# A change to a kernel

A Trainium2 kernel in raw Bass. Each change is traced through the code before it is run; then its result is given, and at the end why.

## The inputs

From the reference program:

~~~python
kernel_name = 'mk_metaformer_d1_conv_nchw1024_r2_adc235'
~~~

The reference program's inputs, by name, type and shape:

~~~text
x: float32 [4, 512, 24, 24]
L0_conv_global_token: float32 [1, 1, 128]
L0_conv_in_proj_w: float32 [512, 128]
L0_conv_conv_w: float32 [256, 4]
L0_conv_conv_b: float32 [256]
L0_conv_x_proj_w: float32 [40, 256]
L0_conv_dt_proj_w: float32 [256, 8]
L0_conv_dt_proj_b: float32 [256]
L0_conv_A_log: float32 [256, 16]
L0_conv_D: float32 [256]
L0_conv_out_proj_w: float32 [128, 256]
L0_ffn_memory_tokens: float32 [256, 128, 512]
L0_ffn_memory_router: float32 [512, 256]
~~~

## The kernel

This version passes the check below. Parts that the changes do not touch are left out, as marked.

~~~python
from contextlib import ExitStack
import concourse.bass as bass
from concourse import mybir
from concourse.bass import ds
F32 = mybir.dt.float32
BF16 = mybir.dt.bfloat16
U32 = mybir.dt.uint32
ACT = mybir.ActivationFunctionType
ALU = mybir.AluOpType
P = 128
BATCH, DIM, HH, WW = 4, 512, 24, 24
Q = DIM // P
HALVES = 2
NS = 16
RANK = 8
TAPS = 4
HIST = TAPS - 1
ROWS = 4
CHUNKS = HH // ROWS
TOK = ROWS * WW
T = TOK * Q
UNITS = CHUNKS * BATCH
SLOT = HIST + T
TOPK = 8
MEM, MT = 256, 128
BC = 2 * NS
PARTS = 3
DTROW = PARTS * BC
XROWS = DTROW + RANK
XP_M = XROWS
NEG_LIMIT = -44.0
EPS_C, EPS_T = 1e-6, 1e-5
LOG_C, LOG_D, LOG_G, LOG_H = 0.34222454, 1.83313539, 0.33814541, 1.75319741 ** 2
POOL_STATES = (5, 7, 9, 11, 13, 15)
NPOOL = len(POOL_STATES)
NDVE = NS - NPOOL
HRING, MRING, CRING = 8, 4, 4
LAG = 3
GRP = 4
STAGES_PER_UNIT = NS + NPOOL
def dve_index(n):
    return sum(1 for m in range(n) if m not in POOL_STATES)
def pool_index(n):
    return POOL_STATES.index(n)
def staged(s):
    return [("C", (s + 1) % NS)], [("B", s + 3)] * (s + 3 in POOL_STATES)
def stage_index(kind, n):
    order = [("C", 0)] + [it for s in range(NS - 1) for part in staged(s) for it in part]
    return order.index((kind, n))
def build(nc, x, tok, w_in, conv_w, conv_b, xp_w, dt_w, dt_b, a_log, dvec, op_w, mem, router, out):
    ctx = ExitStack()
    with ctx:
        def sb(name, shape, dt=F32):
            return ctx.enter_context(nc.sbuf_tensor(name, shape, dt))
        def sem(name):
            return ctx.enter_context(nc.semaphore(name))
        X = sb("X", [P, UNITS * T])
        XN = sb("XN", [P, (UNITS + BATCH) * SLOT])
        CAR = sb("CAR", [P, (UNITS + BATCH) * NS * HALVES])
        SCAN = sb("SCAN", [P, (HRING + MRING) * HALVES * T])
        HB = SCAN[:, 0:HRING * HALVES * T].rearrange("p (r h t) -> p r h t", r=HRING, h=HALVES)
        M = SCAN[:, HRING * HALVES * T:].rearrange("p (r h t) -> p r h t", r=MRING, h=HALVES)
        UDT = sb("UDT", [P, 6 * HALVES * T])
        UDTv = UDT[:, :].rearrange("p (k r h t) -> p k r h t", k=3, r=2, h=HALVES)
        U, DT, DTU = (UDTv[:, k] for k in range(3))
        CS = sb("CS", [P, CRING, T])
        BS = sb("BS", [P, 2, T])
        XC = sb("XC", [P, Q, TOK]); SQ = sb("SQ", [P, Q, TOK])
        LNV = sb("LNV", [P, TOK]); RSTD = sb("RSTD", [P, TOK])
        XC2 = sb("XC2", [P, Q, TOK]); SQ2 = sb("SQ2", [P, Q, TOK])
        LNV2 = sb("LNV2", [P, TOK]); RSTD2 = sb("RSTD2", [P, TOK])
        SG = sb("SG", [P, HALVES, T])
        SGZ = sb("SGZ", [P, HALVES, T])
        SE = sb("SE", [P, HALVES, T])
        SR = sb("SR", [P, HALVES, T])
        SS = sb("SS", [P, HALVES, T])
        GZ = sb("GZ", [P, HALVES, T])
        VV = sb("VV", [P, HALVES, T])
        PT = sb("PT", [DTROW, 2, T], BF16)
        PART = sb("PART", [DTROW, T], BF16)
        LESS = sb("LESS", [DTROW, PARTS - 1])
        XDT = sb("XDT", [P, T])
        WT = sb("WT", [P, HALVES, TAPS, P])
        WZT = sb("WZT", [P, HALVES, P])
        XPT = sb("XPT", [P, HALVES, XP_M])
        DTW = sb("DTW", [P, HALVES, P])
        OPT = sb("OPT", [P, HALVES, P])
        DD = sb("DD", [P, HALVES, P])
        IDENT = sb("IDENT", [P, P]); MEANW = sb("MEANW", [P, P])
        SEL = sb("SEL", [DTROW, BC, P], BF16)
        A = sb("A", [P, HALVES, NS]); AE = sb("AE", [P, HALVES, NS])
        CB_ = sb("conv_bias", [P, HALVES]); DV = sb("DV", [P, HALVES])
        CW = sb("CW", [P, HALVES, TAPS])
        EPSC = sb("EPSC", [P, 1]); EPST = sb("EPST", [P, 1])
        LOGB = sb("LOGB", [P, 2])
        RW = sb("RW", [P, Q, MEM])
        WNAT = SCAN[:, 0:512].rearrange("p (k c) -> p k c", k=4)
        WSC = SCAN[:, 512:1536].rearrange("p (k c) -> p k c", k=8)
        OPNAT = SCAN[:, 1536:1792]
        XPNAT = SCAN[0:RANK + BC, 1792:2048]
        DTNAT = SCAN[:, 2048:2048 + 2 * (XROWS + 1)].rearrange("p (k c) -> p k c", k=2)
        TKC = SCAN[:, 2304:2305]
        TU = SCAN[:, 2306:2308]; TSG = SCAN[:, 2308:2310]; TUC = SCAN[:, 2310:2312]
        TL = SCAN[:, 2312:2314]; TR = SCAN[:, 2576:2578]; TS = SCAN[:, 2578:2580]; TDT = SCAN[:, 2314:2316]; TDU = SCAN[:, 2316:2318]
        UB = SCAN[:, 2320:2576].rearrange("p (k c) -> p k c", k=2)
        GR = 16
        G = SCAN[:, 0:GR * DIM].rearrange("p (r d) -> p r d", r=GR)
        WI = UDT[:, 0:BATCH * TOPK * P].rearrange("p (k t) -> p k t", t=P)
# ... lines 109 to 111 left out
        SCO = SCAN[0:BATCH, GR * DIM + 64:GR * DIM + 64 + MEM]
        TOP = SCAN[0:BATCH, GR * DIM + 320:GR * DIM + 328]
        NMX = SCAN[0:BATCH, GR * DIM + 328:GR * DIM + 329]
        WEX = SCAN[0:BATCH, GR * DIM + 336:GR * DIM + 344]
        WSUM = SCAN[0:BATCH, GR * DIM + 344:GR * DIM + 345]
        WRC = SCAN[0:BATCH, GR * DIM + 345:GR * DIM + 346]
        WNM = SCAN[0:BATCH, GR * DIM + 352:GR * DIM + 360]
        WDG = SCAN[0:BATCH, GR * DIM + 360:GR * DIM + 392].rearrange("p (b k) -> p b k", b=BATCH)
        WBC = SCAN[:, GR * DIM + 400:GR * DIM + 432]
        IDX = sb("IDX", [BATCH, TOPK], U32)
        ONE4 = sb("ONE4", [BATCH, P])
        Yp = ctx.enter_context(nc.psum_tensor("Yp", [P, HALVES, 512], F32))
        DA = ctx.enter_context(nc.psum_tensor("DA", [P, HALVES, 512], F32))
        BB = ctx.enter_context(nc.psum_tensor("BB", [P, 512], F32))
        ST = ctx.enter_context(nc.psum_tensor("ST", [P, 512], F32))
        PP = ctx.enter_context(nc.psum_tensor("PP", [P, HALVES, 512], F32))
        STAT = BB[:, 0:TOK]
        PPT = PP[:, :, 0:T]
# ... lines 130 to 135 left out
        mean_ready = sem("mean_ready"); xc_ready = sem("xc_ready"); sq_ready = sem("sq_ready")
        var_ready = sem("var_ready"); ln_done = sem("ln_done"); rstd_ready = sem("rstd_ready")
        xn_part = sem("xn_part"); xn_ready = sem("xn_ready")
        conv_ready = sem("conv_ready"); clamped = sem("clamped"); sg_chain = sem("sg_chain")
        sg_ready = sem("sg_ready"); u_ready = sem("u_ready"); xp_ready = sem("xp_ready")
        hi_ready = sem("hi_ready"); res_ready = sem("res_ready"); mid_ready = sem("mid_ready")
        parts_ready = sem("parts_ready"); dtp_ready = sem("dtp_ready"); sp_chain = sem("sp_chain")
        sq_e_ready = sem("sq_e_ready"); cr_ready = sem("cr_ready"); r2_ready = sem("r2_ready"); m1_done = sem("m1_done"); dt_ready = sem("dt_ready"); dtu_ready = sem("dtu_ready")
        b_ready = sem("b_ready"); dbu_dve = sem("dbu_dve"); dbu_pool = sem("dbu_pool")
        st_ready = sem("st_ready"); st_copied = sem("st_copied")
        da_ready = sem("da_ready"); scan_done = sem("scan_done"); car_saved = sem("car_saved")
        m_ready = sem("m_ready"); ysum_done = sem("ysum_done")
        z_ready = sem("z_ready"); z_clamped = sem("z_clamped"); sgz_chain = sem("sgz_chain")
        sgz_ready = sem("sgz_ready"); gz_ready = sem("gz_ready"); v_ready = sem("v_ready")
        op_ready = sem("op_ready"); x2_ready = sem("x2_ready")
        mean2_ready = sem("mean2_ready"); xc2_ready = sem("xc2_ready"); sq2_ready = sem("sq2_ready")
        var2_ready = sem("var2_ready"); ln2_done = sem("ln2_done"); rstd2_ready = sem("rstd2_ready")
# ... lines 153 to 156 left out
        N_WLOADS = 11
        block = ctx.enter_context(nc.Block())
        def unit_x(j):
            return X[:, ds(j * T, T)].rearrange("p (q t) -> p q t", q=Q)
        def unit_seq(j):
            return XN[:, ds(j * SLOT + HIST, T)]
        def by_row_parity(ap_qt, r1):
            return ap_qt[:, 2 * r1:2 * r1 + 2, :].rearrange("p r (h w) -> p h w r", w=WW)
        def seq_rows(ap_t, r1):
            return ap_t.rearrange("p (h r w s) -> p h r w s", h=ROWS, r=2, w=WW)[:, :, r1]
        def over_q(ap):
            return ap.unsqueeze(1).broadcast_to([P, Q, TOK])
        def over_halves(ap):
            return ap.unsqueeze(1).broadcast_to([P, HALVES, T])
        def positive(eng, s, v):
            if isinstance(v, int) and v <= 0:
                return
            assert isinstance(v, int) or v.min_val > 0
            eng.wait_ge(s, v)
        def run_units(eng, step, first_main=None):
            def unit(J, par, main=True, front=True, back=True, norm=True):
                prev = back
                for s in range(NS):
                    step(J, par, s, main, front, back, prev, norm)
            unit(-2, 0, main=False, front=False, back=False)
            unit(-1, 1, main=False, back=False)
            if first_main:
                first_main()
            unit(0, 0, back=False)
            unit(1, 1)
            with eng.Fori(1, (UNITS - 2) // 2) as i:
                unit(2 * i, 0)
                unit(2 * i + 1, 1)
            unit(UNITS - 2, 0, norm=False)
            unit(UNITS - 1, 1, front=False, norm=False)
            unit(UNITS, 0, main=False, front=False, norm=False)
# ... lines 193 to 217 left out
            def store(c, b, j):
                sp.wait_ge(out_ready, j + 1)
                sp.dma_start(ov[ds(c, 1), ds(b, 1)].rearrange("c b p q t -> (c b p) q t"),
                             unit_seq(j).rearrange("p (q t) -> p q t", q=Q)).then_inc(stored, 16)
# ... lines 222 to 240 left out
        def _(pool):
# ... lines 242 to 265 left out
            def step(J, par, s, main, front, back, prev, norm):
                f, k, g, N = J + 1, J - 1, J + 2, NS * J + s
                fp = kp = 1 - par
                if main and (s > 0 or prev) or (s == 0 and prev):
                    n1 = (s - 1) % NS
                    unit1 = J if s else J - 1
                    pool.wait_ge(scan_done, 2 * N)
                    pool.wait_ge(st_copied, STAGES_PER_UNIT * unit1 + stage_index("C", n1) + 1)
                    positive(pool, ysum_done, N - MRING)
                    pool.tensor_tensor(M[:, n1 % MRING], HB[:, n1 % HRING],
                                       over_halves(CS[:, n1 % CRING]), ALU.mult).then_inc(m_ready, 1)
                if main and s + 2 in POOL_STATES:
                    n2 = s + 2
                    pool.wait_ge(st_copied, STAGES_PER_UNIT * J + stage_index("B", n2) + 1)
                    pool.wait_ge(dtu_ready, J + 1)
                    pool.wait_ge(car_saved, 4 * BATCH + 4 * J + (n2 - HRING) // GRP + 1)
                    pool.tensor_tensor(HB[:, n2 % HRING], DTU[:, par], over_halves(BS[:, pool_index(n2) % 2]),
                                       ALU.mult).then_inc(dbu_pool, 1)
                if front and s == 10:
                    pool.wait_ge(sq_e_ready, f + 1)
                    pool.tensor_tensor(SE[:, :, :], SE[:, :, :], SR[:, :, :], ALU.mult).then_inc(cr_ready, 1)
                if back and s == 12:
                    pool.wait_ge(rstd2_ready, k + 1)
                    pool.tensor_tensor(XC2[:, :, :], XC2[:, :, :], over_q(RSTD2[:, :]), ALU.mult)\
                        .then_inc(xh2_done, 1)
                if back and s == 13:
                    pool.wait_ge(xh2_done, k + 1)
                    pool.tensor_tensor(unit_seq(k).rearrange("p (q t) -> p q t", q=Q), XC2[:, :, :], unit_x(k),
                                       ALU.add).then_inc(out_ready, 1)
                if front and s == 13:
                    pool.wait_ge(dt_ready, f + 1)
                    pool.tensor_tensor(DTU[:, fp], DT[:, fp], U[:, fp], ALU.mult).then_inc(dtu_ready, 1)
                if norm and s == 6:
                    pool.wait_ge(rstd_ready, g + 1)
                    for r1 in range(2):
                        pool.tensor_tensor(seq_rows(unit_seq(g), r1), by_row_parity(XC[:, :, :], r1),
                                           by_row_parity(over_q(RSTD[:, :]), r1), ALU.mult).then_inc(xn_part, 1)
                    pool.wait_ge(xn_part, 2 * (g + 1))
                    pool.tensor_copy(XN[:, ds((g + BATCH) * SLOT, HIST)],
                                     XN[:, ds(g * SLOT + T, HIST)]).then_inc(xn_ready, 1)
            run_units(pool, step)
        @block.scalar
        def _(act):
# ... lines 309 to 348 left out
            def decay(J, par, n, N, h):
                positive(act, scan_done, 2 * N - 1 + h)
                act.activation(DA[:, h, 0:T], DT[:, par, h], ACT.Exp, scale=A[:, h, n:n + 1])\
                    .then_inc(da_ready, 1)
            def step(J, par, s, main, front, back, prev, norm):
                f, k, g, N = J + 1, J - 1, J + 2, NS * J + s
                fp = kp = 1 - par
                if main:
# ... lines 357 to 360 left out
                    if s < NS - 1 or front:
# ... lines 362 to 364 left out
                        act.wait_ge(st_ready, STAGES_PER_UNIT * unit + stage_index("C", n1) + 1)
                        positive(act, m_ready, N + 2 - CRING)
                        act.activation(CS[:, n1 % CRING], ST[:, 0:T], ACT.Copy).then_inc(st_copied, 1)
                        decay(unit, upar, n1, N + 1, 1)
                    for _, n in staged(s)[1]:
                        act.wait_ge(st_ready, STAGES_PER_UNIT * J + stage_index("B", n) + 1)
                        positive(act, dbu_pool, NPOOL * J + pool_index(n) - 1)
                        act.activation(BS[:, pool_index(n) % 2], ST[:, 0:T], ACT.Copy).then_inc(st_copied, 1)
                if front and s == 4:
                    act.wait_ge(clamped, 2 * f + 2)
                    positive(act, u_ready, f)
                    act.activation(SG[:, :, :], PPT, ACT.Exp, scale=-1.0).then_inc(sg_chain, 1)
                    act.wait_ge(sg_chain, 2 * f + 1)
                    act.activation(SG[:, :, :], SG[:, :, :], ACT.Ln, bias=1.0).then_inc(sg_chain, 1)
                    act.wait_ge(sg_chain, 2 * f + 2)
                    act.activation(SG[:, :, :], SG[:, :, :], ACT.Exp, scale=-1.0).then_inc(sg_ready, 1)
                if front and s == 6:
# ... lines 382 to 385 left out
                if front and s == 7:
                    act.wait_ge(res_ready, f + 1)
                    act.activation(PART[:, :], PP[0:DTROW, 1, 0:T], ACT.Copy).then_inc(mid_ready, 1)
                if back and s == 10:
                    act.wait_ge(xc2_ready, k + 1)
                    act.activation(SQ2[:, :, :], XC2[:, :, :], ACT.Square).then_inc(sq2_ready, 1)
                if back and s == 11:
                    act.wait_ge(var2_ready, k + 1)
                    act.activation(LNV2[:, :], STAT, ACT.Ln, bias=EPST[:, 0:1]).then_inc(ln2_done, 1)
                    act.wait_ge(ln2_done, k + 1)
                    positive(act, out_ready, k)
                    act.activation(RSTD2[:, :], LNV2[:, :], ACT.Exp, scale=-0.5).then_inc(rstd2_ready, 1)
                if front and s == 9:
# ... lines 399 to 401 left out
                    act.wait_ge(sp_chain, 3 * f + 1)
# ... lines 403 to 406 left out
                    act.wait_ge(sp_chain, 3 * f + 3)
                    act.activation(SR[:, :, :], SR[:, :, :], ACT.Exp, scale=-1.0).then_inc(sq_e_ready, 1)
                if front and s == 11:
                    act.wait_ge(cr_ready, f + 1)
                    act.activation(SR[:, :, :], SE[:, :, :], ACT.Square, scale=1.0 / LOG_C).then_inc(r2_ready, 1)
                    act.wait_ge(r2_ready, 2 * f + 1)
                    act.activation(SS[:, :, :], SR[:, :, :], ACT.Square, bias=LOGB[:, 1:2]).then_inc(r2_ready, 1)
                if norm and s == 4:
# ... lines 415 to 417 left out
                if norm and s == 5:
# ... lines 419 to 423 left out
                if main and s == 14:
                    act.wait_ge(z_clamped, J + 1)
                    positive(act, gz_ready, J)
                    act.activation(SGZ[:, :, :], PPT, ACT.Exp, scale=-1.0).then_inc(sgz_chain, 1)
                    act.wait_ge(sgz_chain, 2 * J + 1)
                    act.activation(SGZ[:, :, :], SGZ[:, :, :], ACT.Ln, bias=1.0).then_inc(sgz_chain, 1)
                    act.wait_ge(sgz_chain, 2 * J + 2)
                    act.activation(SGZ[:, :, :], SGZ[:, :, :], ACT.Exp, scale=-1.0).then_inc(sgz_ready, 1)
            def first_main():
                act.wait_ge(dt_ready, 1)
                decay(0, 0, 0, 0, 0)
                act.wait_ge(st_ready, 1)
                act.activation(CS[:, 0], ST[:, 0:T], ACT.Copy).then_inc(st_copied, 1)
                decay(0, 0, 0, 0, 1)
# ... lines 438 to 447 left out
        def _(pe):
# ... lines 449 to 476 left out
            def spread_b(unit, par, n):
                before = NDVE * unit + dve_index(n)
                positive(pe, dbu_dve, before)
                pe.matmul(BB[:, 0:T], SEL[:, n], PT[:, par], start=True, stop=True).then_inc(b_ready, 1)
            def spread_c(unit, par, n):
                positive(pe, st_copied, STAGES_PER_UNIT * unit + stage_index("C", n))
                pe.matmul(ST[:, 0:T], SEL[:, NS + n], PT[:, par], start=True, stop=True).then_inc(st_ready, 1)
            def step(J, par, s, main, front, back, prev, norm):
                f, k, g, N = J + 1, J - 1, J + 2, NS * J + s
                fp = kp = 1 - par
                if main and (s < NS - 1 or front):
                    unit, upar = (J, par) if s < NS - 1 else (J + 1, 1 - par)
                    for _, n in staged(s)[0]:
                        spread_c(unit, upar, n)
# ... lines 491 to 502 left out
                if main:
                    for _, n in staged(s)[1]:
                        pe.wait_ge(st_copied, STAGES_PER_UNIT * J + stage_index("B", n))
                        pe.matmul(ST[:, 0:T], SEL[:, n], PT[:, par], start=True, stop=True).then_inc(st_ready, 1)
                    if norm and s == 4:
                        pe.wait_ge(xc_ready, g + 1)
                    if norm and s == 6:
                        pe.wait_ge(ln_done, g + 1)
                    if back and s == 10:
                        pe.wait_ge(xc2_ready, k + 1)
                    if back and s == 12:
                        pe.wait_ge(ln2_done, k + 1)
                    if s + 2 < NS and s + 2 not in POOL_STATES:
                        spread_b(J, par, s + 2)
                    elif s + 2 >= NS and front:
                        spread_b(J + 1, 1 - par, s + 2 - NS)
                if front and s in (1, 2):
                    h = s - 1
                    if h == 0:
                        pe.wait_ge(xn_ready, f + 1)
                        if main:
                            positive(pe, gz_ready, k + 1)
                    for tap in range(TAPS):
                        last = pe.matmul(PP[:, h, 0:T], WT[:, h, tap], XN[:, ds(f * SLOT + tap, T)],
                                         start=tap == 0, stop=tap == TAPS - 1)
                    last.then_inc(conv_ready, 1)
                if front and s == 6:
# ... lines 530 to 533 left out
                if back and s == 6:
                    pe.wait_ge(v_ready, k + 1)
                    if front:
                        pe.wait_ge(u_ready, f + 1)
# ... lines 538 to 540 left out
                if front and s == 9:
                    pe.wait_ge(hi_ready, f + 1)
                    pe.wait_ge(parts_ready, f + 1)
                    if back:
                        pe.wait_ge(x2_ready, k + 1)
                    for h in range(HALVES):
                        last = pe.matmul(PP[:, h, 0:T], DTW[DTROW:XROWS + 1, h], XDT[DTROW:XROWS + 1, :],
                                         start=True, stop=True, tile_position=(DTROW, 0))
                    last.then_inc(dtp_ready, 1)
                if main and (norm and s in (3, 5) or back and s in (9, 11)):
                    pe.wait_ge(dbu_dve, NDVE * J + dve_index(s + 2))
                if back and s == 9:
                    pe.wait_ge(x2_ready, k + 1)
                    for q in range(Q):
                        last = pe.matmul(STAT, MEANW[:, :], unit_x(k)[:, q], start=q == 0, stop=q == Q - 1)
                    last.then_inc(mean2_ready, 1)
                if back and s == 11:
                    pe.wait_ge(sq2_ready, k + 1)
                    for q in range(Q):
                        last = pe.matmul(STAT, MEANW[:, :], SQ2[:, q], start=q == 0, stop=q == Q - 1)
                    last.then_inc(var2_ready, 1)
                if norm and s == 3:
# ... lines 563 to 566 left out
                    positive(pe, ln_done, g)
# ... lines 568 to 570 left out
                if norm and s == 5:
# ... lines 572 to 575 left out
                if main and s == 13:
                    if front:
                        pe.wait_ge(dt_ready, f + 1)
                    else:
                        pe.wait_ge(x2_ready, k + 1)
                    for h in range(HALVES):
                        last = pe.matmul(PP[:, h, 0:T], WZT[:, h], unit_seq(J), start=True, stop=True)
                    last.then_inc(z_ready, 1)
            def first_main():
                pe.wait_ge(parts_ready, 1)
                pe.wait_ge(ln_done, 2)
                spread_b(0, 0, 0)
                spread_c(0, 0, 0)
                spread_b(0, 0, 1)
# ... lines 590 to 616 left out
        def _(dve):
# ... lines 618 to 661 left out
            def drive(unit, par, n, N):
                positive(dve, m_ready, N - HRING + 1)
                dve.wait_ge(b_ready, NDVE * unit + dve_index(n) + 1)
                dve.tensor_tensor(HB[:, n % HRING], DTU[:, par], over_halves(BB[:, 0:T]), ALU.mult)\
                    .then_inc(dbu_dve, 1)
            def step(J, par, s, main, front, back, prev, norm):
                f, k, g, N = J + 1, J - 1, J + 2, NS * J + s
                fp = kp = 1 - par
                if back and s == LAG:
# ... lines 671 to 697 left out
                if front and s in (2, 3):
                    h = s - 2
                    dve.wait_ge(conv_ready, 2 * f + h + 1)
                    dve.tensor_scalar(PP[:, h, 0:T], PP[:, h, 0:T], CB_[:, h:h + 1], NEG_LIMIT, ALU.add, ALU.max)\
                        .then_inc(clamped, 1)
                if front and s == 5:
                    dve.wait_ge(sg_ready, f + 1)
                    dve.tensor_tensor(U[:, fp], PPT, SG[:, :, :], ALU.mult).then_inc(u_ready, 1)
                if back and s == 7:
# ... lines 707 to 711 left out
                if front and s == 7:
                    dve.wait_ge(hi_ready, f + 1)
                    dve.scalar_tensor_tensor(out=PP[0:DTROW, 1, 0:T], in0=PART[:, :], scalar=LESS[:, 0:1],
                                             in1=PP[0:DTROW, 1, 0:T], op0=ALU.mult, op1=ALU.add)\
                        .then_inc(res_ready, 1)
                if back and s == 9:
                    dve.wait_ge(mean2_ready, k + 1)
                    positive(dve, out_ready, k)
                    dve.tensor_tensor(XC2[:, :, :], unit_x(k), over_q(STAT), ALU.subtract).then_inc(xc2_ready, 1)
                if front and s == 8:
# ... lines 722 to 725 left out
                if norm and s == 3:
                    dve.wait_ge(mean_ready, g + 1)
                    positive(dve, xn_ready, g)
                    dve.tensor_tensor(XC[:, :, :], unit_x(g), over_q(STAT), ALU.subtract).then_inc(xc_ready, 1)
                if front and s == 12:
# ... lines 731 to 733 left out
                    dve.wait_ge(r2_ready, 2 * f + 2)
# ... lines 735 to 737 left out
                    dve.wait_ge(m1_done, 2 * f + 2)
                    dve.scalar_tensor_tensor(out=DT[:, fp], in0=PPT, scalar=0.0, in1=SE[:, :, :],
                                             op0=ALU.max, op1=ALU.add).then_inc(dt_ready, 1)
                if main and s == 13:
                    dve.wait_ge(z_ready, J + 1)
                    dve.tensor_scalar(PPT, PPT, NEG_LIMIT, None, ALU.max).then_inc(z_clamped, 1)
                if main and s == 15:
                    dve.wait_ge(sgz_ready, J + 1)
                    positive(dve, v_ready, J)
                    dve.tensor_tensor(GZ[:, :, :], PPT, SGZ[:, :, :], ALU.mult).then_inc(gz_ready, 1)
            def first_main():
                dve.wait_ge(dtu_ready, 1)
                drive(0, 0, 0, 0)
# ... lines 751 to 785 left out
_NAMES = ["x", "L0_conv_global_token", "L0_conv_in_proj_w", "L0_conv_conv_w", "L0_conv_conv_b",
          "L0_conv_x_proj_w", "L0_conv_dt_proj_w", "L0_conv_dt_proj_b", "L0_conv_A_log", "L0_conv_D",
          "L0_conv_out_proj_w", "L0_ffn_memory_tokens", "L0_ffn_memory_router"]
def kernel(**inputs):
# ... lines 790 to 794 left out
    for name in _NAMES:
        a = np.ascontiguousarray(inputs[name])
        arrays[f"in_{name}"] = a
        args.append(nc.dram_tensor(f"in_{name}", a.shape, mybir.dt.from_np(a.dtype), kind="ExternalInput").ap())
    shape = inputs["x"].shape
    result = nc.dram_tensor("out_0", shape, F32, kind="ExternalOutput").ap()
# ... lines 801 to 804 left out
~~~

## The check

Each version is built for the chip and then run in the instruction-level simulator with its race detector on. The run must end, and the outputs must be finite and agree with the reference within bounds. A version can fail by a data race, a semaphore race, a deadlock, NaN or inf, wrong values, a read of memory that it has not written, or a refusal by the build. The simulator fills memory that was never written with NaN and refuses most reads of bytes that still belong to an earlier tile. The race detector takes semaphore waits and drains, with what follows from them, as order. Queue order serves between TensorE's matmuls and transposes, except in the row-tile case below; on another engine it does not order a compute instruction's write after an earlier compute instruction's read, whatever the distance. It also counts as data races, when nothing orders them, two engines on one PSUM bank and 32-partition quadrant, reads included; two matmuls from different row tiles of one tiling mode into one bank and quadrant; and two Pool instructions in which different Q7 cores both read or both write the same 16 partitions, the cores being counted from each operand's start partition. A wait on an engine's compute instruction covers its earlier compute instructions. Most reads of SBUF or PSUM bytes last written under another tensor's name are refused, padding included.

## Change 1, to the kernel above

~~~diff
--- before.py
+++ after.py
@@ -31,7 +31,7 @@
 NEG_LIMIT = -44.0
 EPS_C, EPS_T = 1e-6, 1e-5
 LOG_C, LOG_D, LOG_G, LOG_H = 0.34222454, 1.83313539, 0.33814541, 1.75319741 ** 2
-POOL_STATES = (5, 7, 9, 11, 13, 15)
+POOL_STATES = (3, 5, 7, 9, 11)
 NPOOL = len(POOL_STATES)
 NDVE = NS - NPOOL
 HRING, MRING, CRING = 8, 4, 4
@@ -43,9 +43,9 @@
 def pool_index(n):
     return POOL_STATES.index(n)
 def staged(s):
-    return [("C", (s + 1) % NS)], [("B", s + 3)] * (s + 3 in POOL_STATES)
+    return [("B", s + 3)] * (s + 3 in POOL_STATES) + [("C", (s + 1) % NS)]
 def stage_index(kind, n):
-    order = [("C", 0)] + [it for s in range(NS - 1) for part in staged(s) for it in part]
+    order = [("C", 0)] + [use for s in range(NS - 1) for use in staged(s)]
     return order.index((kind, n))
 def build(nc, x, tok, w_in, conv_w, conv_b, xp_w, dt_w, dt_b, a_log, dvec, op_w, mem, router, out):
     ctx = ExitStack()
@@ -125,7 +125,7 @@
         BB = ctx.enter_context(nc.psum_tensor("BB", [P, 512], F32))
         ST = ctx.enter_context(nc.psum_tensor("ST", [P, 512], F32))
         PP = ctx.enter_context(nc.psum_tensor("PP", [P, HALVES, 512], F32))
-        STAT = BB[:, 0:TOK]
+        STAT = PP[:, 1, 0:TOK]; STAT2 = PP[:, 0, 0:TOK]
         PPT = PP[:, :, 0:T]
         w_loaded = sem("w_loaded"); x0_loaded = sem("x0_loaded"); x_loaded = sem("x_loaded")
         ffn_loaded = sem("ffn_loaded")
@@ -140,7 +140,7 @@
         sg_ready = sem("sg_ready"); u_ready = sem("u_ready"); xp_ready = sem("xp_ready")
         hi_ready = sem("hi_ready"); res_ready = sem("res_ready"); mid_ready = sem("mid_ready")
         parts_ready = sem("parts_ready"); dtp_ready = sem("dtp_ready"); sp_chain = sem("sp_chain")
-        sq_e_ready = sem("sq_e_ready"); cr_ready = sem("cr_ready"); r2_ready = sem("r2_ready"); m1_done = sem("m1_done"); dt_ready = sem("dt_ready"); dtu_ready = sem("dtu_ready")
+        relu_done = sem("relu_done"); sq_e_ready = sem("sq_e_ready"); cr_ready = sem("cr_ready"); r2_ready = sem("r2_ready"); m1_done = sem("m1_done"); dt_ready = sem("dt_ready"); dtu_ready = sem("dtu_ready")
         b_ready = sem("b_ready"); dbu_dve = sem("dbu_dve"); dbu_pool = sem("dbu_pool")
         st_ready = sem("st_ready"); st_copied = sem("st_copied")
         da_ready = sem("da_ready"); scan_done = sem("scan_done"); car_saved = sem("car_saved")
@@ -281,21 +281,21 @@
                     pool.wait_ge(car_saved, 4 * BATCH + 4 * J + (n2 - HRING) // GRP + 1)
                     pool.tensor_tensor(HB[:, n2 % HRING], DTU[:, par], over_halves(BS[:, pool_index(n2) % 2]),
                                        ALU.mult).then_inc(dbu_pool, 1)
-                if front and s == 10:
+                if front and s == 11:
                     pool.wait_ge(sq_e_ready, f + 1)
                     pool.tensor_tensor(SE[:, :, :], SE[:, :, :], SR[:, :, :], ALU.mult).then_inc(cr_ready, 1)
-                if back and s == 12:
+                if back and s == 13:
                     pool.wait_ge(rstd2_ready, k + 1)
                     pool.tensor_tensor(XC2[:, :, :], XC2[:, :, :], over_q(RSTD2[:, :]), ALU.mult)\
                         .then_inc(xh2_done, 1)
-                if back and s == 13:
+                if back and s == 14:
                     pool.wait_ge(xh2_done, k + 1)
                     pool.tensor_tensor(unit_seq(k).rearrange("p (q t) -> p q t", q=Q), XC2[:, :, :], unit_x(k),
                                        ALU.add).then_inc(out_ready, 1)
                 if front and s == 13:
                     pool.wait_ge(dt_ready, f + 1)
                     pool.tensor_tensor(DTU[:, fp], DT[:, fp], U[:, fp], ALU.mult).then_inc(dtu_ready, 1)
-                if norm and s == 6:
+                if norm and s == 15:
                     pool.wait_ge(rstd_ready, g + 1)
                     for r1 in range(2):
                         pool.tensor_tensor(seq_rows(unit_seq(g), r1), by_row_parity(XC[:, :, :], r1),
@@ -362,78 +362,84 @@
                         if n1 == 0:
                             act.wait_ge(dt_ready, unit + 1)
                         decay(unit, upar, n1, N + 1, 0)
-                        act.wait_ge(st_ready, STAGES_PER_UNIT * unit + stage_index("C", n1) + 1)
-                        positive(act, m_ready, N + 2 - CRING)
-                        act.activation(CS[:, n1 % CRING], ST[:, 0:T], ACT.Copy).then_inc(st_copied, 1)
+                    act.wait_ge(st_ready, STAGES_PER_UNIT * J + stage_index("C", s) + 1)
+                    positive(act, m_ready, N + 1 - CRING)
+                    act.activation(CS[:, s % CRING], ST[:, 0:T], ACT.Copy).then_inc(st_copied, 1)
+                    if s < NS - 1 or front:
                         decay(unit, upar, n1, N + 1, 1)
-                    for _, n in staged(s)[1]:
+                    for n in [n for kind, n in staged(s) if kind == "B"]:
                         act.wait_ge(st_ready, STAGES_PER_UNIT * J + stage_index("B", n) + 1)
                         positive(act, dbu_pool, NPOOL * J + pool_index(n) - 1)
                         act.activation(BS[:, pool_index(n) % 2], ST[:, 0:T], ACT.Copy).then_inc(st_copied, 1)
-                if front and s == 4:
+                if front and s == 3:
                     act.wait_ge(clamped, 2 * f + 2)
                     positive(act, u_ready, f)
-                    act.activation(SG[:, :, :], PPT, ACT.Exp, scale=-1.0).then_inc(sg_chain, 1)
+                    act.activation(SG[:, :, :], U[:, fp], ACT.Exp, scale=-1.0).then_inc(sg_chain, 1)
                     act.wait_ge(sg_chain, 2 * f + 1)
                     act.activation(SG[:, :, :], SG[:, :, :], ACT.Ln, bias=1.0).then_inc(sg_chain, 1)
+                if front and s == 4:
                     act.wait_ge(sg_chain, 2 * f + 2)
                     act.activation(SG[:, :, :], SG[:, :, :], ACT.Exp, scale=-1.0).then_inc(sg_ready, 1)
-                if front and s == 6:
+                if front and s == 5:
                     act.wait_ge(xp_ready, f + 1)
                     positive(act, parts_ready, f)
                     act.activation(PART[:, :], PP[0:DTROW, 1, 0:T], ACT.Copy)
                     act.activation(XDT[DTROW:XROWS, :], PP[DTROW:XROWS, 1, 0:T], ACT.Copy).then_inc(hi_ready, 1)
-                if front and s == 7:
+                if front and s == 6:
                     act.wait_ge(res_ready, f + 1)
                     act.activation(PART[:, :], PP[0:DTROW, 1, 0:T], ACT.Copy).then_inc(mid_ready, 1)
-                if back and s == 10:
-                    act.wait_ge(xc2_ready, k + 1)
-                    act.activation(SQ2[:, :, :], XC2[:, :, :], ACT.Square).then_inc(sq2_ready, 1)
-                if back and s == 11:
-                    act.wait_ge(var2_ready, k + 1)
-                    act.activation(LNV2[:, :], STAT, ACT.Ln, bias=EPST[:, 0:1]).then_inc(ln2_done, 1)
-                    act.wait_ge(ln2_done, k + 1)
-                    positive(act, out_ready, k)
-                    act.activation(RSTD2[:, :], LNV2[:, :], ACT.Exp, scale=-0.5).then_inc(rstd2_ready, 1)
-                if front and s == 9:
+                if front and s == 8:
                     act.wait_ge(dtp_ready, f + 1)
                     positive(act, dt_ready, f)
                     act.activation(SE[:, :, :], PPT, ACT.Abs).then_inc(sp_chain, 1)
+                    act.activation(DT[:, fp], PPT, ACT.Relu).then_inc(relu_done, 1)
+                if front and s == 9:
                     act.wait_ge(sp_chain, 3 * f + 1)
                     act.activation(SE[:, :, :], SE[:, :, :], ACT.Exp, scale=-1.0).then_inc(sp_chain, 1)
                     act.wait_ge(sp_chain, 3 * f + 2)
                     act.activation(SR[:, :, :], SE[:, :, :], ACT.Ln, bias=LOGB[:, 0:1], scale=1.0 / LOG_C)\
                         .then_inc(sp_chain, 1)
+                if front and s == 10:
                     act.wait_ge(sp_chain, 3 * f + 3)
                     act.activation(SR[:, :, :], SR[:, :, :], ACT.Exp, scale=-1.0).then_inc(sq_e_ready, 1)
+                if back and s == 11:
+                    act.wait_ge(xc2_ready, k + 1)
+                    act.activation(SQ2[:, :, :], XC2[:, :, :], ACT.Square).then_inc(sq2_ready, 1)
                 if front and s == 11:
                     act.wait_ge(cr_ready, f + 1)
                     act.activation(SR[:, :, :], SE[:, :, :], ACT.Square, scale=1.0 / LOG_C).then_inc(r2_ready, 1)
+                if front and s == 12:
                     act.wait_ge(r2_ready, 2 * f + 1)
                     act.activation(SS[:, :, :], SR[:, :, :], ACT.Square, bias=LOGB[:, 1:2]).then_inc(r2_ready, 1)
-                if norm and s == 4:
+                if back and s == 12:
+                    act.wait_ge(var2_ready, k + 1)
+                    act.activation(LNV2[:, :], STAT2, ACT.Ln, bias=EPST[:, 0:1]).then_inc(ln2_done, 1)
+                    act.wait_ge(ln2_done, k + 1)
+                    positive(act, out_ready, k)
+                    act.activation(RSTD2[:, :], LNV2[:, :], ACT.Exp, scale=-0.5).then_inc(rstd2_ready, 1)
+                if norm and s == 13:
                     act.wait_ge(xc_ready, g + 1)
                     positive(act, var_ready, g)
                     act.activation(SQ[:, :, :], XC[:, :, :], ACT.Square).then_inc(sq_ready, 1)
-                if norm and s == 5:
+                if main and s == 13:
+                    act.wait_ge(z_clamped, J + 1)
+                    positive(act, gz_ready, J)
+                    act.activation(SGZ[:, :, :], GZ[:, :, :], ACT.Exp, scale=-1.0).then_inc(sgz_chain, 1)
+                if norm and s == 14:
                     act.wait_ge(var_ready, g + 1)
                     act.activation(LNV[:, :], STAT, ACT.Ln, bias=EPSC[:, 0:1]).then_inc(ln_done, 1)
                     act.wait_ge(ln_done, g + 1)
                     positive(act, xn_ready, g)
                     act.activation(RSTD[:, :], LNV[:, :], ACT.Exp, scale=-0.5).then_inc(rstd_ready, 1)
                 if main and s == 14:
-                    act.wait_ge(z_clamped, J + 1)
-                    positive(act, gz_ready, J)
-                    act.activation(SGZ[:, :, :], PPT, ACT.Exp, scale=-1.0).then_inc(sgz_chain, 1)
                     act.wait_ge(sgz_chain, 2 * J + 1)
                     act.activation(SGZ[:, :, :], SGZ[:, :, :], ACT.Ln, bias=1.0).then_inc(sgz_chain, 1)
+                if main and s == 15:
                     act.wait_ge(sgz_chain, 2 * J + 2)
                     act.activation(SGZ[:, :, :], SGZ[:, :, :], ACT.Exp, scale=-1.0).then_inc(sgz_ready, 1)
             def first_main():
                 act.wait_ge(dt_ready, 1)
                 decay(0, 0, 0, 0, 0)
-                act.wait_ge(st_ready, 1)
-                act.activation(CS[:, 0], ST[:, 0:T], ACT.Copy).then_inc(st_copied, 1)
                 decay(0, 0, 0, 0, 1)
             run_units(act, step, first_main)
             act.wait_ge(f_dve, 1)
@@ -478,16 +484,22 @@
                 before = NDVE * unit + dve_index(n)
                 positive(pe, dbu_dve, before)
                 pe.matmul(BB[:, 0:T], SEL[:, n], PT[:, par], start=True, stop=True).then_inc(b_ready, 1)
+            def spread_b_pool(unit, par, n):
+                pe.wait_ge(st_copied, STAGES_PER_UNIT * unit + stage_index("B", n))
+                pe.matmul(ST[:, 0:T], SEL[:, n], PT[:, par], start=True, stop=True).then_inc(st_ready, 1)
             def spread_c(unit, par, n):
                 positive(pe, st_copied, STAGES_PER_UNIT * unit + stage_index("C", n))
                 pe.matmul(ST[:, 0:T], SEL[:, NS + n], PT[:, par], start=True, stop=True).then_inc(st_ready, 1)
             def step(J, par, s, main, front, back, prev, norm):
                 f, k, g, N = J + 1, J - 1, J + 2, NS * J + s
                 fp = kp = 1 - par
-                if main and (s < NS - 1 or front):
-                    unit, upar = (J, par) if s < NS - 1 else (J + 1, 1 - par)
-                    for _, n in staged(s)[0]:
-                        spread_c(unit, upar, n)
+                if main:
+                    if s + 2 < NS and s + 2 not in POOL_STATES:
+                        spread_b(J, par, s + 2)
+                    elif s + 2 >= NS and front:
+                        spread_b(J + 1, 1 - par, s + 2 - NS)
+                if main and s + 3 in POOL_STATES:
+                    spread_b_pool(J, par, s + 3)
                 if main and s >= LAG or prev and s < LAG:
                     n3 = (s - LAG) % NS
                     pe.wait_ge(m_ready, N - LAG + 1)
@@ -500,90 +512,88 @@
                 if main and s == 7:
                     for h in range(HALVES):
                         pe.matmul(Yp[:, h, 0:T], DD[:, h], U[:, par, h], start=False, stop=False)
-                if main:
-                    for _, n in staged(s)[1]:
-                        pe.wait_ge(st_copied, STAGES_PER_UNIT * J + stage_index("B", n))
-                        pe.matmul(ST[:, 0:T], SEL[:, n], PT[:, par], start=True, stop=True).then_inc(st_ready, 1)
-                    if norm and s == 4:
-                        pe.wait_ge(xc_ready, g + 1)
-                    if norm and s == 6:
-                        pe.wait_ge(ln_done, g + 1)
-                    if back and s == 10:
-                        pe.wait_ge(xc2_ready, k + 1)
-                    if back and s == 12:
-                        pe.wait_ge(ln2_done, k + 1)
-                    if s + 2 < NS and s + 2 not in POOL_STATES:
-                        spread_b(J, par, s + 2)
-                    elif s + 2 >= NS and front:
-                        spread_b(J + 1, 1 - par, s + 2 - NS)
-                if front and s in (1, 2):
-                    h = s - 1
-                    if h == 0:
+                if front and s < 3:
+                    if s == 0:
                         pe.wait_ge(xn_ready, f + 1)
-                        if main:
-                            positive(pe, gz_ready, k + 1)
-                    for tap in range(TAPS):
+                        positive(pe, relu_done, f)
+                        positive(pe, z_clamped, J)
+                        positive(pe, ln2_done, k)
+                    for m in range(s * 3, min(s * 3 + 3, HALVES * TAPS)):
+                        h, tap = m // TAPS, m % TAPS
+                        if m == TAPS:
+                            pe.wait_ge(ln_done, g)
                         last = pe.matmul(PP[:, h, 0:T], WT[:, h, tap], XN[:, ds(f * SLOT + tap, T)],
                                          start=tap == 0, stop=tap == TAPS - 1)
-                    last.then_inc(conv_ready, 1)
-                if front and s == 6:
+                        if tap == TAPS - 1:
+                            last.then_inc(conv_ready, 1)
+                if front and s == 5:
                     pe.wait_ge(u_ready, f + 1)
                     for h in range(HALVES):
                         last = pe.matmul(PP[0:XROWS, 1, 0:T], XPT[:, h], U[:, fp, h], start=h == 0, stop=h == 1)
                     last.then_inc(xp_ready, 1)
-                if back and s == 6:
+                if back and s == 5:
                     pe.wait_ge(v_ready, k + 1)
                     if front:
-                        pe.wait_ge(u_ready, f + 1)
+                        pe.wait_ge(clamped, 2 * f + 1)
                     for h in range(HALVES):
                         last = pe.matmul(PP[:, 0, 0:T], OPT[:, h], VV[:, h], start=h == 0, stop=h == 1)
                     last.then_inc(op_ready, 1)
-                if front and s == 9:
+                if front and s == 7:
                     pe.wait_ge(hi_ready, f + 1)
-                    pe.wait_ge(parts_ready, f + 1)
                     if back:
                         pe.wait_ge(x2_ready, k + 1)
                     for h in range(HALVES):
+                        if h == 1:
+                            pe.wait_ge(parts_ready, f + 1)
                         last = pe.matmul(PP[:, h, 0:T], DTW[DTROW:XROWS + 1, h], XDT[DTROW:XROWS + 1, :],
                                          start=True, stop=True, tile_position=(DTROW, 0))
                     last.then_inc(dtp_ready, 1)
-                if main and (norm and s in (3, 5) or back and s in (9, 11)):
-                    pe.wait_ge(dbu_dve, NDVE * J + dve_index(s + 2))
                 if back and s == 9:
                     pe.wait_ge(x2_ready, k + 1)
+                    if front:
+                        pe.wait_ge(relu_done, f + 1)
                     for q in range(Q):
-                        last = pe.matmul(STAT, MEANW[:, :], unit_x(k)[:, q], start=q == 0, stop=q == Q - 1)
+                        last = pe.matmul(STAT2, MEANW[:, :], unit_x(k)[:, q], start=q == 0, stop=q == Q - 1)
                     last.then_inc(mean2_ready, 1)
-                if back and s == 11:
-                    pe.wait_ge(sq2_ready, k + 1)
-                    for q in range(Q):
-                        last = pe.matmul(STAT, MEANW[:, :], SQ2[:, q], start=q == 0, stop=q == Q - 1)
-                    last.then_inc(var2_ready, 1)
-                if norm and s == 3:
+                if main and s == 10:
+                    if back:
+                        pe.wait_ge(xc2_ready, k + 1)
+                    elif front:
+                        pe.wait_ge(relu_done, f + 1)
+                    for h in range(HALVES):
+                        last = pe.matmul(PP[:, h, 0:T], WZT[:, h], unit_seq(J), start=True, stop=True)
+                    last.then_inc(z_ready, 1)
+                if norm and s == 12:
                     if isinstance(g, int) and g == 0:
                         pe.wait_ge(x0_loaded, 16)
                     else:
                         pe.wait_ge(x_loaded, 16 * (UNITS - 1))
-                    positive(pe, ln_done, g)
+                    if main:
+                        pe.wait_ge(z_clamped, J + 1)
+                    elif front:
+                        pe.wait_ge(relu_done, f + 1)
                     for q in range(Q):
                         last = pe.matmul(STAT, MEANW[:, :], unit_x(g)[:, q], start=q == 0, stop=q == Q - 1)
                     last.then_inc(mean_ready, 1)
-                if norm and s == 5:
+                if back and s == 12:
+                    if main:
+                        pe.wait_ge(z_clamped, J + 1)
+                    pe.wait_ge(sq2_ready, k + 1)
+                    for q in range(Q):
+                        last = pe.matmul(STAT2, MEANW[:, :], SQ2[:, q], start=q == 0, stop=q == Q - 1)
+                    last.then_inc(var2_ready, 1)
+                if norm and s == 14:
                     pe.wait_ge(sq_ready, g + 1)
                     for q in range(Q):
                         last = pe.matmul(STAT, MEANW[:, :], SQ[:, q], start=q == 0, stop=q == Q - 1)
                     last.then_inc(var_ready, 1)
-                if main and s == 13:
-                    if front:
-                        pe.wait_ge(dt_ready, f + 1)
+                if main and (s < NS - 1 or front):
+                    if s < NS - 1:
+                        spread_c(J, par, s + 1)
                     else:
-                        pe.wait_ge(x2_ready, k + 1)
-                    for h in range(HALVES):
-                        last = pe.matmul(PP[:, h, 0:T], WZT[:, h], unit_seq(J), start=True, stop=True)
-                    last.then_inc(z_ready, 1)
+                        spread_c(J + 1, 1 - par, 0)
             def first_main():
                 pe.wait_ge(parts_ready, 1)
-                pe.wait_ge(ln_done, 2)
                 spread_b(0, 0, 0)
                 spread_c(0, 0, 0)
                 spread_b(0, 0, 1)
@@ -667,6 +677,9 @@
             def step(J, par, s, main, front, back, prev, norm):
                 f, k, g, N = J + 1, J - 1, J + 2, NS * J + s
                 fp = kp = 1 - par
+                if back and s == 1:
+                    dve.wait_ge(sgz_ready, k + 1)
+                    dve.tensor_tensor(GZ[:, :, :], GZ[:, :, :], SGZ[:, :, :], ALU.mult).then_inc(gz_ready, 1)
                 if back and s == LAG:
                     dve.wait_ge(ysum_done, NS * (k + 1))
                     dve.wait_ge(gz_ready, k + 1)
@@ -695,56 +708,56 @@
                         dve.tensor_tensor_scan(HB[:, s % HRING, h], DA[:, h, 0:T], HB[:, s % HRING, h],
                                                CAR[:, ds(J * NS * HALVES + s * HALVES + h, 1)],
                                                ALU.mult, ALU.add).then_inc(scan_done, 1)
-                if front and s in (2, 3):
-                    h = s - 2
-                    dve.wait_ge(conv_ready, 2 * f + h + 1)
-                    dve.tensor_scalar(PP[:, h, 0:T], PP[:, h, 0:T], CB_[:, h:h + 1], NEG_LIMIT, ALU.add, ALU.max)\
-                        .then_inc(clamped, 1)
-                if front and s == 5:
+                if front and s == 2:
+                    for h in range(HALVES):
+                        dve.wait_ge(conv_ready, 2 * f + h + 1)
+                        dve.tensor_scalar(U[:, fp, h], PP[:, h, 0:T], CB_[:, h:h + 1], NEG_LIMIT, ALU.add, ALU.max)\
+                            .then_inc(clamped, 1)
+                if front and s == 4:
+                    dve.wait_ge(clamped, 2 * f + 2)
                     dve.wait_ge(sg_ready, f + 1)
-                    dve.tensor_tensor(U[:, fp], PPT, SG[:, :, :], ALU.mult).then_inc(u_ready, 1)
-                if back and s == 7:
+                    dve.tensor_tensor(U[:, fp], U[:, fp], SG[:, :, :], ALU.mult).then_inc(u_ready, 1)
+                if front and s == 6:
+                    dve.wait_ge(hi_ready, f + 1)
+                    dve.scalar_tensor_tensor(out=PP[0:DTROW, 1, 0:T], in0=PART[:, :], scalar=LESS[:, 0:1],
+                                             in1=PP[0:DTROW, 1, 0:T], op0=ALU.mult, op1=ALU.add)\
+                        .then_inc(res_ready, 1)
+                if back and s == 6:
                     dve.wait_ge(op_ready, k + 1)
                     for r1 in range(2):
                         xr = by_row_parity(unit_x(k), r1)
                         last = dve.tensor_tensor(xr, xr, seq_rows(PP[:, 0, 0:T], r1), ALU.add)
                     last.then_inc(x2_ready, 1)
                 if front and s == 7:
-                    dve.wait_ge(hi_ready, f + 1)
-                    dve.scalar_tensor_tensor(out=PP[0:DTROW, 1, 0:T], in0=PART[:, :], scalar=LESS[:, 0:1],
-                                             in1=PP[0:DTROW, 1, 0:T], op0=ALU.mult, op1=ALU.add)\
-                        .then_inc(res_ready, 1)
-                if back and s == 9:
-                    dve.wait_ge(mean2_ready, k + 1)
-                    positive(dve, out_ready, k)
-                    dve.tensor_tensor(XC2[:, :, :], unit_x(k), over_q(STAT), ALU.subtract).then_inc(xc2_ready, 1)
-                if front and s == 8:
                     dve.wait_ge(mid_ready, f + 1)
                     dve.scalar_tensor_tensor(out=PT[:, fp], in0=PART[:, :], scalar=LESS[:, 1:2],
                                              in1=PP[0:DTROW, 1, 0:T], op0=ALU.mult, op1=ALU.add)\
                         .then_inc(parts_ready, 1)
-                if norm and s == 3:
-                    dve.wait_ge(mean_ready, g + 1)
-                    positive(dve, xn_ready, g)
-                    dve.tensor_tensor(XC[:, :, :], unit_x(g), over_q(STAT), ALU.subtract).then_inc(xc_ready, 1)
+                if back and s == 9:
+                    dve.wait_ge(mean2_ready, k + 1)
+                    positive(dve, out_ready, k)
+                    dve.tensor_tensor(XC2[:, :, :], unit_x(k), over_q(STAT2), ALU.subtract).then_inc(xc2_ready, 1)
+                if main and s == 11:
+                    dve.wait_ge(z_ready, J + 1)
+                    if back:
+                        dve.wait_ge(v_ready, k + 1)
+                    dve.tensor_scalar(GZ[:, :, :], PPT, NEG_LIMIT, None, ALU.max).then_inc(z_clamped, 1)
                 if front and s == 12:
                     dve.wait_ge(r2_ready, 2 * f + 1)
                     dve.scalar_tensor_tensor(out=SE[:, :, :], in0=SR[:, :, :], scalar=LOG_D, in1=SE[:, :, :],
                                              op0=ALU.add, op1=ALU.mult).then_inc(m1_done, 1)
+                if norm and s == 12:
+                    dve.wait_ge(mean_ready, g + 1)
+                    positive(dve, xn_ready, g)
+                    dve.tensor_tensor(XC[:, :, :], unit_x(g), over_q(STAT), ALU.subtract).then_inc(xc_ready, 1)
+                if front and s == 13:
                     dve.wait_ge(r2_ready, 2 * f + 2)
                     dve.wait_ge(m1_done, 2 * f + 1)
                     dve.scalar_tensor_tensor(out=SE[:, :, :], in0=SS[:, :, :], scalar=LOG_H, in1=SE[:, :, :],
                                              op0=ALU.add, op1=ALU.mult).then_inc(m1_done, 1)
+                    dve.wait_ge(relu_done, f + 1)
                     dve.wait_ge(m1_done, 2 * f + 2)
-                    dve.scalar_tensor_tensor(out=DT[:, fp], in0=PPT, scalar=0.0, in1=SE[:, :, :],
-                                             op0=ALU.max, op1=ALU.add).then_inc(dt_ready, 1)
-                if main and s == 13:
-                    dve.wait_ge(z_ready, J + 1)
-                    dve.tensor_scalar(PPT, PPT, NEG_LIMIT, None, ALU.max).then_inc(z_clamped, 1)
-                if main and s == 15:
-                    dve.wait_ge(sgz_ready, J + 1)
-                    positive(dve, v_ready, J)
-                    dve.tensor_tensor(GZ[:, :, :], PPT, SGZ[:, :, :], ALU.mult).then_inc(gz_ready, 1)
+                    dve.tensor_tensor(DT[:, fp], DT[:, fp], SE[:, :, :], ALU.add).then_inc(dt_ready, 1)
             def first_main():
                 dve.wait_ge(dtu_ready, 1)
                 drive(0, 0, 0, 0)
~~~

### Trace

1. Hunks in order.
- POOL_STATES becomes (3,5,7,9,11): NPOOL 5, NDVE 11, STAGES_PER_UNIT 21.
- `staged` lists B before C; `stage_index` follows.
- STAT moves from BB to PP bank 1; STAT2 is PP bank 0.
- New semaphore relu_done.
- Pool: cr, xh2, out and the norm group move to s 11, 13, 14, 15.
- ACT: CS copy one step later; SG reads U; Relu writes DT; SGZ reads GZ; chains split and moved.
- PE: spread_b first, spread_b_pool, conv three taps per step, PP users reordered with new waits, spread_c last; first_main loses `ln_done`.
- DVE: clamps write U and GZ, gz multiply at s 1 of the next unit, DT add without PSUM.

2. Does ST order agree on both sides? `order` is C0, B3, C1, C2, B5, C3 and so on: 1+15+5=21. PE issues C0 in first_main, then at s=0 B3 and C1, at s=1 C2, at s=2 B5 and C3. ACT takes C(s), then B(s+3), at step s. At s=15 PE issues C0 of J+1, index 21(J+1). For the last unit C15 is still copied, because that copy sits outside the `front` test. The counts match, and each spread waits for the copy before it.

3. BS has two slots, but NPOOL is now odd. Is slot 0 overwritten early? In unit J, n=3 (index 0) waits `NPOOL*J + 0 - 1` = 5J-1, while the previous user of slot 0 is n=11 of J-1, number 5J-1, which needs dbu_pool 5J. The printed wait is one short. However, ACT at s=0 first runs `positive(act, m_ready, N + 1 - CRING)` = 16J-3. That is Pool's product for n=12, issued at Pool step 13, after the n=11 drive at Pool step 9. A wait on an engine's compute instruction covers its earlier compute instructions, so the read has finished. The other indices wait for the right count (index 1: 5J, while 5J-1 is enough).

4. CS: the copy of state N needs product N-4, hence m_ready N-3, which is what the wait says.

5. HB[3] is now written by Pool at s=1. `4*BATCH + 4*J + (3-8)//4 + 1` = 16+4J-1, and the predecessor n=11 of J-1 is in group 2, count 16+4(J-1)+3: equal. The old scan is covered by scan_done 2N. Pool's own old read of HB is covered by ysum_done N-4, since PE waited for m_ready. For J=0 HB[3] overlaps TKC and UB of setup; Pool has waited for dt_ready 1, whose chain passes late DVE, ACT and PE instructions. The setup text itself is left out.

6. PP bank 0 in a middle unit, J=4 (f=5, k=3, g=6). Conv waits relu_done 5, z_clamped 4 and ln2_done 3: the last ACT Relu, DVE clamp and ACT LNV2 reads. The out-projection waits clamped 11, the h=0 read. The dt matmul waits x2_ready 4. Mean2 waits relu_done 6, and Abs precedes Relu on ACT. z waits xc2_ready 4. Var2 waits z_clamped 5 and sq2_ready 4. Each reader is waited for before the next write.

7. PP bank 1, same unit. Conv at m=4 waits ln_done 6. The x-projection waits u_ready 6, which follows the h=1 clamp on DVE. ACT's PART and XDT copies, DVE's res, ACT's mid and DVE's PT write chain through hi, res, mid, parts; dt h=1 waits parts_ready 6. z follows relu_done 6. Mean waits z_clamped 5; var waits sq_ready 7, behind xc_ready. The Trainium skill's PSUM page asks for guarding by bank and quadrant; these waits do so. The K=9 row-tile dt matmul is separated from its full-array neighbours by these semaphores.

8. Edges. J=-1: f=0, conv skips relu_done and waits ln_done 1; mean waits relu_done 1. J=0: z waits relu_done 2. J=UNITS-2: ln_done UNITS is the final count. J=UNITS-1: no conv, and the out-projection into bank 0 must follow the LNV2 read of the previous unit; v_ready follows DVE's wait on sgz_ready at s=1, and ACT raised that at s=15, after LNV2 at s=12. In the Fori, k is at least 1, so the `min_val` assert holds. J=UNITS has no z, and var2 waits sq2_ready.

9. DT is now written by ACT, which also reads it in decay. Queue order does not cover that write after read. DT[fp] belonged to J-1; ACT's decay in step s waits scan_done 2N+1, and each scan consumed its da_ready, so by s=8 all J-1 decays are finished. Pool's DTU read of J-1 ran at s=13 of J-2; ACT waited for cr_ready in J-1 at s=11, later on Pool. DVE's add waits relu_done f+1. Closed.

10. U is written earlier, at s=2. The DD matmul and x-projection of J-1 precede conv on PE, and conv_ready covers them. Pool's DTU read is covered through r2_ready and cr_ready. The in-place product waits clamped 2f+2 and sg_ready.

11. GZ and SGZ. The clamp at s=11 waits v_ready k+1, after VV read GZ. ACT's SGZ Exp waits z_clamped and gz_ready J. The multiply waits sgz_ready. ACT in-place chains wait sgz_chain across steps. LNV, SQ, SE, SR and SS reuse: LNV's write follows var_ready, sq, xc and xn_ready g; SE, SR and SS follow dt_ready f.

12. Could the order deadlock? PE at step s waits for C(s), copied by ACT after scan N h0; that scan needs the spread from PE step s-2 (step s-3 for a state in POOL_STATES) and the decay from ACT step s-1. Tails run forward: clamp 2, Exp 3, Ln to sg 4, u 4, xp 5, hi 5, res 6, mid 6, parts 7, dtp 7, relu 8, mean2 9, xc2 9, z 10, clamp 11, sq2 11, var2 12, mean 12, xc 12, sq 13, var 14, rstd 14, xn 15, next conv 0. Pool cr 11 takes sq_e 10; ACT's Square 11 follows; dt 13, DTU 13. In ACT s=11 SQ2 waits only DVE s=9. No backward edge appears. DVE's drive placement is partly left out: step.

13. XN and operands. Pool's norm at s=15 precedes PE's conv through xn_ready f+1; z reads unit J already waited for. XC's rewrite waits xn_ready g. DVE's tensor operations take at most one PSUM input, outputs are SBUF or fp32 PSUM, and GpSimd touches no PSUM. Removing `ln_done` in first_main fits, since STAT has left BB.

14. Left open: J=-2 now writes STAT into PP bank 1 behind x0_loaded alone, and whether setup still reads PP there lies in left-out lines (setup on PE, ACT and DVE). No printed line shows a fault. The riskiest new access is the BS slot 0 reuse with an odd NPOOL, closed by `positive(act, m_ready, N + 1 - CRING)`. The forecast is a pass; the residual risk is a PSUM race during setup.

Verdict before the run: it passes the check (chance of passing: 77 in 100).

### Result

The version passed the check.

## Why change 1 passed

A near version deadlocked:

~~~text
DeadlockException: Deadlock detected!
simulate(): machine quiescent with 21 timeline(s) still parked — deadlock:
  core 0 I-1650: parked on SemWait { wait: SyncWait { sync_type: semaphore, id: 140, ant_name: Some("st_ready"), wait_mode: sem_ge_imm, wait_value: Some(3), wait_reg: None }, receive_overhead_ns: 8 }
  core 0 I-3104: parked on SemWait { wait: SyncWait { sync_type: semaphore, id: 141, ant_name: Some("st_copied"), wait_mode: sem_ge_imm, wait_value: Some(2), wait_reg: None }, receive_overhead_ns: 29 }
[cut]
~~~

From that version to this one:

~~~diff
--- before.py
+++ after.py
@@ -44,7 +44,7 @@
     return POOL_STATES.index(n)
 def staged(s):
-    return [("C", (s + 1) % NS)], [("B", s + 3)] * (s + 3 in POOL_STATES)
+    return [("B", s + 3)] * (s + 3 in POOL_STATES) + [("C", (s + 1) % NS)]
 def stage_index(kind, n):
-    order = [("C", 0)] + [it for s in range(NS - 1) for part in staged(s) for it in part]
+    order = [("C", 0)] + [use for s in range(NS - 1) for use in staged(s)]
     return order.index((kind, n))
 def build(nc, x, tok, w_in, conv_w, conv_b, xp_w, dt_w, dt_b, a_log, dvec, op_w, mem, router, out):
@@ -368,5 +368,5 @@
                     if s < NS - 1 or front:
                         decay(unit, upar, n1, N + 1, 1)
-                    for _, n in staged(s)[1]:
+                    for n in [n for kind, n in staged(s) if kind == "B"]:
                         act.wait_ge(st_ready, STAGES_PER_UNIT * J + stage_index("B", n) + 1)
                         positive(act, dbu_pool, NPOOL * J + pool_index(n) - 1)
@@ -485,4 +485,7 @@
                 positive(pe, dbu_dve, before)
                 pe.matmul(BB[:, 0:T], SEL[:, n], PT[:, par], start=True, stop=True).then_inc(b_ready, 1)
+            def spread_b_pool(unit, par, n):
+                pe.wait_ge(st_copied, STAGES_PER_UNIT * unit + stage_index("B", n))
+                pe.matmul(ST[:, 0:T], SEL[:, n], PT[:, par], start=True, stop=True).then_inc(st_ready, 1)
             def spread_c(unit, par, n):
                 positive(pe, st_copied, STAGES_PER_UNIT * unit + stage_index("C", n))
@@ -491,8 +494,11 @@
                 f, k, g, N = J + 1, J - 1, J + 2, NS * J + s
                 fp = kp = 1 - par
-                if main and (s < NS - 1 or front):
-                    unit, upar = (J, par) if s < NS - 1 else (J + 1, 1 - par)
-                    for _, n in staged(s)[0]:
-                        spread_c(unit, upar, n)
+                if main:
+                    if s + 2 < NS and s + 2 not in POOL_STATES:
+                        spread_b(J, par, s + 2)
+                    elif s + 2 >= NS and front:
+                        spread_b(J + 1, 1 - par, s + 2 - NS)
+                if main and s + 3 in POOL_STATES:
+                    spread_b_pool(J, par, s + 3)
                 if main and s >= LAG or prev and s < LAG:
                     n3 = (s - LAG) % NS
@@ -507,12 +513,4 @@
                     for h in range(HALVES):
                         pe.matmul(Yp[:, h, 0:T], DD[:, h], U[:, par, h], start=False, stop=False)
-                if main:
-                    for _, n in staged(s)[1]:
-                        pe.wait_ge(st_copied, STAGES_PER_UNIT * J + stage_index("B", n))
-                        pe.matmul(ST[:, 0:T], SEL[:, n], PT[:, par], start=True, stop=True).then_inc(st_ready, 1)
-                    if s + 2 < NS and s + 2 not in POOL_STATES:
-                        spread_b(J, par, s + 2)
-                    elif s + 2 >= NS and front:
-                        spread_b(J + 1, 1 - par, s + 2 - NS)
                 if front and s < 3:
                     if s == 0:
@@ -590,4 +588,9 @@
                         last = pe.matmul(STAT, MEANW[:, :], SQ[:, q], start=q == 0, stop=q == Q - 1)
                     last.then_inc(var_ready, 1)
+                if main and (s < NS - 1 or front):
+                    if s < NS - 1:
+                        spread_c(J, par, s + 1)
+                    else:
+                        spread_c(J + 1, 1 - par, 0)
             def first_main():
                 pe.wait_ge(parts_ready, 1)
~~~

The most fragile place is ST, one PSUM buffer that takes C and B spreads in turn, each waiting for the copy of the one before. ACT's copy of C now comes one step later: step s copies C(s), then B(s+3). At J=0, s=0 the passing `staged` gives C0, B3, C1. PE's `spread_b_pool(J, par, s + 3)` waits st_copied 1, met by C0's copy. ACT then sees st_ready 2 and copies B3. The trailing `spread_c(J, par, s + 1)` waits st_copied 2, and ACT copies C1 in step 1.

The near version kept C first. PE issued C1 and then needed `stage_index("B", 3)` = 2 copies for B3. ACT, still in step 0, needed 3 spreads for B3 and would copy C1 only in step 1. The message shows these values: st_ready parked at 3, st_copied at 2. That I-1650 is ACT's wait and I-3104 is PE's is likely; the message names no engine.

The rule comes from the code: the order in which PE fills ST must be the order in which ACT empties it. The kernel before the change also put C first, but its ACT copied C(s+1) before B(s+3) in the same step, so the orders agreed.

The trace in hindsight. The forecast was right. Step 2 decided it: it set PE's order B3, C1 against ACT's C(s), then B(s+3), and counted 21 stages. Step 12 followed the chain across steps but did not single out the cycle that the near version met. In step 3 the BS wait 5J-1 is indeed one below the needed 5J, and m_ready 16J-3 covers it.

Steps 5 (setup), 9 (the scan's da_ready wait), 12 (drive placement) and 14 (setup's use of PP) rested partly on left-out lines. The pass settles these for the simulator, including the early write of STAT into PP bank 1; on a chip they are not run.

To carry over. When a consumer of a shared single buffer is moved by a step, write out the producer's fill order and the consumer's drain order for the first step with both kinds of use, with the wait values, and check that they agree.
